# A change to a kernel

A Trainium2 kernel in raw Bass. Each change is traced through the code before it is run; then its result is given, and at the end why.

## The inputs

The reference program's inputs, by name, type and shape:

~~~text
L0_attn_hidden_states: float32 [8, 512, 128]
L0_attn_norm_w: float32 [128]
L0_attn_in_proj_w: float32 [128, 5152]
L0_attn_conv_w: float32 [3072, 4]
L0_attn_conv_b: float32 [3072]
L0_attn_dt_bias: float32 [32]
L0_attn_A_log: float32 [32]
L0_attn_D: float32 [32]
L0_attn_gate_norm_w: float32 [2048]
L0_attn_out_proj_w: float32 [2048, 128]
L0_ffn_ln1_g: float32 [128]
L0_ffn_ln1_b: float32 [128]
L0_ffn_w1: float32 [512, 128]
L0_ffn_b1: float32 [512]
L0_ffn_ln2_g: float32 [512]
L0_ffn_ln2_b: float32 [512]
L0_ffn_w2: float32 [128, 512]
L0_ffn_b2: float32 [128]
~~~

## The kernel

This version passes the check below. Parts that the changes do not touch are left out, as marked.

~~~python
from contextlib import ExitStack
import numpy as np
import concourse.bass as bass
from concourse import mybir
F32 = mybir.dt.float32
F32R = mybir.dt.float32r
BF16 = mybir.dt.bfloat16
ALU = mybir.AluOpType
ACT = mybir.ActivationFunctionType
AX_X = mybir.AxisListType.X
P = 128
NB, S, DM = 8, 512, 128
H, HP, G, NS, KW = 32, 64, 8, 64, 4
DI = H * HP
CH = S // P
NCH = NB * CH
UNITS, R = G // 2, 4
SLOTS = UNITS * R
TILES = 10
CONVS = 6
HID = 512
HT = HID // P
# ... lines 23 to 26 left out
PLAN = [[2], [3, 4], [1, 0], [5]]
TAPS = [[(2, 1), (2, 2), (2, 3)], [(3, 1), (3, 2), (4, 1), (3, 3), (4, 2), (4, 3)],
        [(1, 1), (0, 1), (1, 2), (1, 3), (0, 2), (0, 3)], [(5, 1), (5, 2), (5, 3)]]
CONV_ORDER = [(q, t) for q in range(UNITS) for r in range(R) for t in PLAN[r]]
NCONV = len(CONV_ORDER)
def tap_numbers():
    found, n = {}, 0
    for q in range(UNITS):
        for r in range(R):
            for t, shift in TAPS[r]:
                found[q, t, shift] = n
                n += 1
    return found
TAP = tap_numbers()
NTAP = len(TAP)
# ... lines 42 to 50 stand in the diff
XO_SLOT = LAG_OUT
def back(b, n, lag):
    m = n - lag
    while m < 0:
        b, m = b - 1, m + SLOTS
    if isinstance(b, int) and not 0 <= b < NB:
        return None
    return b, m
def following(b):
    return None if isinstance(b, int) and b + 1 >= NB else b + 1
def misc_plan():
    plan = []
    for q in range(UNITS):
        for r in range(R):
            n = 4 * q + r
# ... lines 66 to 81 left out
MISC = misc_plan()
# ... lines 83 to 89 left out
def proj_position(n, t):
    return PROJ.index((n, t))
# ... lines 92 to 95 left out
def build(nc, hid_in, norm_w, in_w, conv_w, conv_b, dt_bias, a_log, d_skip, gnorm_w, out_w,
          ln1_g, ln1_b, w1, b1, ln2_g, ln2_b, w2, b2, out):
    ctx = ExitStack()
    with ctx:
# ... lines 100 to 103 left out
        def sem(name):
            return ctx.enter_context(nc.semaphore(name))
# ... lines 106 to 113 left out
        w_out = sb("w_out", [P, SLOTS, DM])
# ... lines 115 to 123 left out
        w2x = sb("w2x", [P, HT, WCOL])
        fg1 = sb("fg1", [P, 1])
        fb1 = sb("fb1", [P, 2])
        b1p = sb("b1p", [P, HT])
        b1s = sb("b1s", [P, HT])
        b2row = sb("b2row", [P, DM])
        bias2 = sb("bias2", [P, DM])
        qdiag = sb("qdiag", [P, DM])
# ... lines 132 to 134 left out
        xn_dram = nc.dram_tensor("xn_scratch", (P, NCH, DM), F32, kind="Internal").ap()
        res_dram = nc.dram_tensor("residual_scratch", (P, NCH, DM), F32, kind="Internal").ap()
        x1_dram = nc.dram_tensor("x1_scratch", (P, NCH, DM), F32, kind="Internal").ap()
        xn_hi = sb("xn_hi", [P, 2, S], F32R)
        xn_lo = sb("xn_lo", [P, 2, S], F32R)
        xn_stage = sb("xn_stage", [P, CH, DM])
        r_stage = sb("r_stage", [P, CH, DM])
# ... lines 142 to 163 left out
        bank = [pb(f"bank{i}", [P, S]) for i in range(8)]
        proj_bank, bc_bank, misc_bank, y_bank, out_bank = bank[0:2], bank[2:4], bank[4:6], bank[6], bank[7]
        def x_bank(b):
            return bank[6] if b == 0 else bank[b % 2]
        def tile_bank(b, n, t):
            if isinstance(b, int) and b == 0 and n < R:
                return bank[FIRST_BANKS[CONV_ORDER.index((0, t))]]
# ... lines 171 to 177 left out
        xg = [t.rearrange("p (c d) -> p c d", d=DM) for t in quarter]
# ... lines 179 to 183 left out
        var_eps, root, newton, r1, r2, r12, res_scale, res_bias = (stat[:, 256 + 32 * i:288 + 32 * i] for i in range(8))
        ones_p = stat[:, 512:640]
        da3 = work[:, 4096:5632].bitcast(BF16).rearrange("p (k b i) -> p k b i", k=3, b=NB)
        pr3 = raw_w[:, 2048:3584].bitcast(BF16).rearrange("p (k b i) -> p k b i", k=3, b=NB)
        xn_cm = (sq, rbs)
        w_dt = raw_w2[:, DT0 - 4096:DT0 - 4096 + H]
        prod = raw_w[:, 1024:2048]
        zeros = bt[:, 0, :]
        da_cols, pr_cols = (t[:, :].rearrange("p (c b i) -> p c b i", c=CH, b=NB) for t in (da_parts, pr_parts))
        w_loaded = [sem(f"w_loaded_{q}") for q in range(UNITS)]
        aux_loaded = sem("aux_loaded")
        w2_loaded = sem("w2_loaded")
        wo_loaded = sem("wo_loaded")
        small_loaded = sem("small_loaded")
        x_loaded = [sem(f"x_loaded_{i}") for i in range(4)]
# ... lines 199 to 204 stand in the diff
        wdt_done = sem("wdt_done")
        xn0_t = sem("xn0_t")
        in_stats = sem("in_stats")
        in_aggr = sem("in_aggr")
        rstep_v = sem("rstep_v")
        rstep_a = sem("rstep_a")
        xn_done = sem("xn_done")
        xn_t = sem("xn_t")
        xn_copied = sem("xn_copied")
        resid = sem("resid")
        w_norm = sem("w_norm")
        whi = sem("whi")
        wlo = sem("wlo")
        raw_parts = sem("raw_parts")
        raw_parts_v = sem("raw_parts_v")
# ... lines 220 to 260 left out
        hstep = sem("hstep")
# ... lines 262 to 271 left out
        rbc_copied = sem("rbc_copied")
        normed = sem("normed")
        x1_done = sem("x1_done")
# ... lines 275 to 292 left out
        f_add = sem("f_add")
        f_mm2 = sem("f_mm2")
        f_ms = sem("f_ms")
        f_y = sem("f_y")
        f_hr = sem("f_hr")
        f_out = sem("f_out")
        f_stored = sem("f_stored")
# ... lines 300 to 324 left out
        def raw_t(i):
            return work[:, 1024 * i:1024 * i + 1024].rearrange("p (c d) -> p c d", d=DM)
        qw, qt = conv[:, 0:2, :], conv[:, 2:4, :]
        ones = xn_stage[:, 0, :]
        qs = xn_stage[:, 1, :]
        q_magic = qs[:, 40:41]
        free_h = w_hi[:, 0:UNITS - 1, :, :].rearrange("p q t d -> p (q t d)")
        fhi = [free_h[:, S * k:S * k + S] for k in (0, 1)]
        flo = [free_h[:, S * k:S * k + S] for k in (2, 3)]
        dt_flat = dt_all[:, :, :].rearrange("p c h -> p (c h)")
        homes = [chan[:, 1, :], chan[:, 2, :], dt_flat[:, 0:S], dt_flat[:, S:2 * S], cbs[:, 0, :], cbs[:, 1, :], gate[:, 0, :]]
        fx = [t.rearrange("p (c d) -> p c d", d=DM) for t in homes] + [r_stage[:, :, :]]
        fxn = [t.rearrange("p (c d) -> p c d", d=DM) for t in (chan[:, 5, :], xdt[:, 0, :])]
        g2row, b2beta = chan[:, 3, :], chan[:, 4, :]
        fsq = [[xdt[:, 1, :], xdt[:, 2, :]], [chan[:, 3, :]] * 2, [chan[:, 4, :]] * 2, [cdec[:, 0, :]] * 2]
        fge = lm[:, :, :, :].rearrange("p (k a) b s -> p k (a b) s", k=2)
        fst = xn_stage[:, 2:4, :].rearrange("p c d -> p (c d)")
        bn_x = fst[:, 0:6 * CH].rearrange("p (c k) -> p c k", k=6)
# ... lines 343 to 352 stand in the diff
        def reach(eng, s, value):
            if value > 0:
                eng.wait_ge(s, value)
        def item(i):
            return 0 <= i < NB
        def tile_sources(q):
            found = []
            bsrc = raw_w2[:, P * q:P * q + P]
            csrc = raw_w2[:, G * NS + P * q:G * NS + P * q + P]
            found.append((0, (bsrc, lambda w: w[:, q, 0, :])))
            found.append((1, (csrc, lambda w: w[:, q, 1, :])))
            for t0, at in ((2, X0), (CONVS, Z0)):
                src = raw_w[:, at + 512 * q:at + 512 * q + 512].rearrange("p (a r d) -> p r a d", a=2, r=R)
                found.append((t0, (src, lambda w, t0=t0: w[:, q, t0:t0 + R, :].rearrange("p r (a d) -> p r a d", a=2))))
            return found
        NSMALL = 2 + 2 * UNITS * 2 + 4 + 4
# ... lines 369 to 376 left out
        def _(sp):
# ... lines 378 to 385 left out
            with nc.allow_non_contiguous_dma(reason="small parameters"):
# ... lines 387 to 389 left out
                for a in range(2):
                    half = slice(HP * a, HP * a + HP)
                    for q in range(UNITS):
                        sp.dma_start(cw[half, q, 2:CONVS, :],
                                     conv_w[0:DI].rearrange("(q a r p) k -> q a p r k", q=UNITS, a=2, r=R)[q, a]).then_inc(small_loaded, 16)
                        sp.dma_start(cb_bias[half, q, 2:CONVS],
                                     conv_b[0:DI].rearrange("(q a r p) -> q a p r", q=UNITS, a=2, r=R)[q, a]).then_inc(small_loaded, 16)
                for t, at in ((0, DI), (1, DI + G * NS)):
                    sp.dma_start(cw[:, :, t, :], conv_w[at:at + G * NS].rearrange("(q p) k -> p q k", p=P)).then_inc(small_loaded, 16)
                    sp.dma_start(cb_bias[:, :, t], conv_b[at:at + G * NS].rearrange("(q p) -> p q", p=P)).then_inc(small_loaded, 16)
# ... lines 400 to 412 left out
            with nc.allow_non_contiguous_dma(reason="small parameters"):
                for a in range(2):
                    half = slice(HP * a, HP * a + HP)
                    for q in range(UNITS):
                        sp.dma_start(gnw[half, R * q:R * q + R],
                                     gnorm_w.rearrange("(q a r p) -> q a p r", q=UNITS, a=2, r=R)[q, a]).then_inc(aux_loaded, 16)
                        sp.dma_start(dskip[half, R * q:R * q + R],
# ... lines 420 to 441 left out
            def batch(b):
# ... lines 443 to 446 left out
                if not (isinstance(b, int) and b == 0):
                    sp.wait_ge(x1_done, b)
# ... lines 449 to 456 left out
            sp.dma_start(qw[:, 0, :].rearrange("p (t d) -> p t d", d=DM), w1.rearrange("(t p) d -> p t d", p=P)).then_inc(q_load, 16)
            sp.dma_start(qw[:, 1, :], w2).then_inc(q_load, 16)
            sp.dma_start(b2row[:, :], b2.rearrange("(o h) -> o h", o=1).broadcast_to([P, DM])).then_inc(b2_load, 16)
            def load(i):
                sp.dma_start(fx[i], x1_dram[:, CH * i:CH * i + CH, :]).then_inc(f_loaded[i], 16)
            sp.wait_ge(cdec_done, NB * SLOTS - R)
            sp.wait_ge(skipped, NB * SLOTS - 7)
            load(0)
            load(1)
            sp.wait_ge(skipped, NB * SLOTS - 6)
            sp.dma_start(g2row, ln2_g.rearrange("(o h) -> o h", o=1).broadcast_to([P, HID])).then_inc(rows_load, 16)
            sp.wait_ge(skipped, NB * SLOTS - 5)
            sp.dma_start(b2beta, ln2_b.rearrange("(o h) -> o h", o=1).broadcast_to([P, HID])).then_inc(rows_load, 16)
            sp.wait_ge(xdt_done, 2 * CH * NB * SLOTS)
            load(2)
            load(3)
            sp.wait_ge(m_done, NB * SLOTS)
            load(4)
# ... lines 475 to 484 stand in the diff
            gp.memset(neghalf[:, :], -0.5).then_inc(consts, 1)
            gp.memset(eps_c[:, :], EPS).then_inc(consts, 1)
            gp.memset(zeros, 0.0).then_inc(consts, 1)
            gp.memset(blockones[:, :], 0.0).then_inc(consts, 1)
            gp.wait_ge(consts, 5)
            i4 = ident4[:, :].rearrange("p (c i) -> p c i", c=CH)
            gp.affine_select(out=i4, in_=i4, compare_op=ALU.not_equal, fill=1.0, base=0,
                             pattern=[[0, CH], [-1, P]], channel_multiplier=1).then_inc(ident_done, 1)
            gp.wait_ge(ident_done, 1)
            for a in range(2):
                gp.memset(blockones[HP * a:HP * a + HP, a:a + 1], 1.0).then_inc(consts, 1)
                gp.wait_ge(consts, 6 + a)
            gp.memset(sel[:, :, :], 0.0).then_inc(consts, 1)
            gp.wait_ge(consts, 8)
# ... lines 499 to 517 left out
            def slot(b, n):
# ... lines 519 to 528 left out
                def normalise():
                    if back(b, n, LAG_NORM) is None:
                        return
                    bb, m = back(b, n, LAG_NORM)
                    if b == NB and m >= LATE_M:
                        return
                    v = m // R
                    after(gp, rbc_copied, UNITS, bb, v)
                    after(gp, sq_done, SLOTS, bb, m)
                    gp.tensor_tensor(gated[:, v % 2, m % R, :], gated[:, v % 2, m % R, :], rbs[:, :], ALU.mult).then_inc(normed, 1)
                def decay_product():
                    if back(b, n, LAG_M) is None:
                        return
                    bb, m = back(b, n, LAG_M)
                    mq, mr = divmod(m, R)
                    after(gp, cb_copied, 2 * UNITS, bb, 2 * mq + 1)
                    after(gp, xw_done, NXW * SLOTS, bb, NXW * (m + 1) - 1)
                    gp.tensor_tensor(lm[:, mr, :, :], lm[:, mr, :, :], cbs[:, :, :], ALU.mult).then_inc(m_done, 1)
                def square_sum():
                    if yy is None or yy[1] % R == 0:
                        return
                    bb, m = yy
                    after(gp, sq_done, SLOTS, bb, m)
                    after(gp, ssum_step, 3 * UNITS, bb, 3 * (m // R) + m % R - 2)
                    gp.tensor_tensor(ssum[:, m // R % 2, :], ssum[:, m // R % 2, :], sq[:, :], ALU.add).then_inc(ssum_step, 1)
                def root():
                    if back(b, n, LAG_VAR) is None:
                        return
                    bb, m = back(b, n, LAG_VAR)
                    v = m // R
                    after(gp, var_copied, UNITS, bb, v)
                    after(gp, rexp_done, UNITS, bb, v - 1)
# ... lines 561 to 568 stand in the diff
                    square_sum()
                    decay_product()
                else:
                    normalise()
                    decay_product()
                    square_sum()
            def row_root(i):
                if not item(i):
                    return
                gp.wait_ge(f_xaggr, CH * i + CH)
                gp.tensor_tensor(ve_x, mv_x[:, :, 1], eps_c[:, 0:CH], ALU.add).then_inc(f_xeps, 1)
                gp.wait_ge(f_xeps, i + 1)
                reach(gp, f_xn, CH * i)
                gp.tensor_tensor(r_x, ve_x, neghalf[:, 0:CH], ALU.pow).then_inc(f_xr, 1)
            def hidden_root(i):
# ... lines 584 to 586 left out
                reach(gp, f_out, CH * i)
                gp.tensor_tensor(r_h, ve_h, neghalf[:, 0:CH], ALU.pow).then_inc(f_hr, 1)
            def add_bias(i):
# ... lines 590 to 593 left out
                gp.tensor_tensor(fx[i], fx[i], bias2[:, :].unsqueeze(1).broadcast_to([P, CH, DM]), ALU.add).then_inc(f_xb, 1)
            def add_squares(i):
                if not item(i):
                    return
                total = fsq[0][i % 2]
                gp.wait_ge(f_add_v, i + 1)
                for t in range(2, HT):
                    gp.wait_ge(f_sq, HT * i + t + 1)
                    reach(gp, f_add, (HT - 2) * i + t - 2)
                    gp.tensor_tensor(total, total, fsq[t][0], ALU.add).then_inc(f_add, 1)
# ... lines 604 to 624 left out
        def _(act):
# ... lines 626 to 630 left out
            def raw_copy(b):
# ... lines 632 to 634 left out
                act.activation(xn_cm[b % 2][:, :], bank[b % 2][:, :], ACT.Copy).then_inc(xn_copied, 1)
            def scale_weights(q):
                act.wait_ge(w_loaded[q], 16)
                for at in (X0, Z0):
                    src = raw_w[:, at + 512 * q:at + 512 * q + 512]
# ... lines 640 to 644 left out
            def start_tile(k):
# ... lines 646 to 650 left out
                act.activation(conv_of(0, k), bank[FIRST_BANKS[k]][:, :], ACT.Identity,
# ... lines 652 to 664 left out
            act.activation(xn_hi[:, 0, :], bank[6][:, :], ACT.Copy).then_inc(hi_done, 1)
# ... lines 666 to 691 left out
            for h in range(2):
                act.wait_ge(pr_t, 4 * h + 4)
                act.activation(da3[:, 0, 4 * h:4 * h + 4, 1:P], bank[2 + h][:, :].rearrange("p (b i) -> p b i", i=P)[:, :, 1:P],
# ... lines 695 to 710 left out
            def slot(b, n):
# ... lines 712 to 714 left out
                def weigh():
# ... lines 716 to 722 left out
                    for c in range(CH - 1):
                        for a in range(2):
                            half = slice(HP * a, HP * a + HP)
                            act.activation(xw[:, mr % 2, c, half], xdt[:, mr, P * c + HP * a:P * c + HP * a + HP], ACT.Copy,
                                           scale=lm[:, mr, a, P * c + P - 1:P * c + P]).then_inc(xw_done, 1)
                def convolve():
                    if not real or (b == 0 and n < R):
                        return
                    for t in PLAN[r]:
                        ci = CONV_ORDER.index((q, t))
# ... lines 733 to 736 left out
                def activate(k):
# ... lines 738 to 743 left out
                    i = CONV_ORDER.index((pq, t))
# ... lines 745 to 748 left out
                    elif t == 1:
# ... lines 750 to 753 left out
                def scale_x():
# ... lines 755 to 759 left out
                    for c in range(CH):
                        for a in range(2):
                            at = P * c + HP * a
                            head = 8 * (m // R) + 4 * a + r
                            dt_h = dt_all[:, bass.ds(bb * CH + c, 1), head:head + 1].rearrange("p c h -> p (c h)")
                            act.activation(xdt[:, r, at:at + HP], misc_of("xt", n)[:, at:at + HP], ACT.Copy, scale=dt_h).then_inc(xdt_done, 1)
# ... lines 766 to 817 left out
                def copy_factor():
# ... lines 819 to 827 left out
                    act.activation(rbs[:, :], misc_of("rbc", n), ACT.Copy).then_inc(rbc_copied, 1)
# ... lines 829 to 837 left out
                elif r == 1:
# ... lines 839 to 848 left out
                elif r == 2:
# ... lines 850 to 865 left out
            def gelu(i, t):
                act.wait_ge(f_mm1, HT * i + t + 1)
                if t == 0:
                    act.wait_ge(y_ready, NB * SLOTS - (2 if i == 0 else 0))
                    act.wait_ge(q_b1s, 1)
                    reach(act, f_mm2, i - 1)
                act.activation(fge[:, i % 2, t, :], h_bank[t % 2][:, :], ACT.Gelu, scale=qs[:, 12:13],
                               bias=b1s[:, t:t + 1]).then_inc(f_gelu, 1)
            def hidden_square(i, t):
                act.wait_ge(f_gelu, HT * i + t + 1)
                if t == 0:
                    act.wait_ge(skipped, NB * SLOTS - R)
                    act.wait_ge(q_rows, 2)
                    reach(act, f_mm2, i - 1)
                elif t == 1:
                    reach(act, f_add_v, i)
                else:
                    reach(act, f_add, (HT - 2) * (i - 1) + t - 1)
                act.activation(fsq[t][i % 2], fge[:, i % 2, t, :], ACT.Square).then_inc(f_sq, 1)
            def high_rows(i):
                if not item(i):
                    return
                act.wait_ge(f_t, i + 1)
                reach(act, f_mm1, HT * (i - 1))
                act.activation(fhi[i % 2], bank[0][:, :], ACT.Copy, scale=fg1[:, :]).then_inc(f_hi, 1)
            def step(i):
                gelu(i, 0)
                gelu(i, 1)
                high_rows(i + 1)
# ... lines 895 to 911 left out
                act.activation(w_out[:, k, :], w_out[:, k, :], ACT.Copy, scale=gnw[:, k:k + 1]).then_inc(wo_scaled, 1)
            for n in range(R + 1, SLOTS):
                slot(0, n)
            for b in range(1, NB - 1):
                for n in range(SLOTS):
                    slot(b, n)
            for n in range(SLOTS):
                slot(NB - 1, n)
            for n in range(SLOTS):
                slot(NB, n)
                if n == 1:
                    act.wait_ge(q_load, 32)
                    for k in range(2):
                        act.activation(qt[:, k, :], qw[:, k, :], ACT.Abs, accum_out=qs[:, k:k + 1]).then_inc(q_abs, 1)
                if n == 4:
# ... lines 927 to 939 stand in the diff
                    act.wait_ge(q_t, 2)
                    act.activation(w2x[:, :, 0:DM], bank[3][:, :].rearrange("p (t d) -> p t d", d=DM), ACT.Copy).then_inc(q_copied, 1)
        @block.vector
        def _(dve):
            V = nc.vector
            V.memset(ones_p, 1.0).then_inc(ones_done, 1)
            V.memset(da3[:, :, :, 0:1].rearrange("p k b i -> p (k b) i"), 0.0)
            for i in range(4):
                dve.wait_ge(x_loaded[i], 16)
                for c in range(8):
                    V.bn_stats(bn_in[:, 8 * i + c, :], xg[i][:, c, :]).then_inc(in_stats, 1)
                dve.wait_ge(in_stats, 8 * i + 8)
                for c in range(8):
                    V.bn_aggr(mv_in[:, 8 * i + c, :], bn_in[:, 8 * i + c, :]).then_inc(in_aggr, 1)
            dve.wait_ge(in_aggr, NCH)
# ... lines 955 to 960 left out
            for k, r in enumerate((r1, r2)):
# ... lines 962 to 968 left out
                if k == 0:
                    dve.wait_ge(col_sum, 1)
                    V.scalar_tensor_tensor(out=w_dt, in0=bank[7][:, 0:H], scalar=-1.0 / DM, in1=w_dt,
# ... lines 972 to 979 left out
            def normalise_input(first, last):
                for k in range(first, last):
# ... lines 982 to 986 left out
            V.tensor_tensor(xn_lo[:, 0, :], bank[6][:, :], xn_hi[:, 0, :].bitcast(F32), ALU.subtract).then_inc(lo_done, 1)
# ... lines 988 to 1002 left out
            def slot(b, n):
# ... lines 1004 to 1013 left out
                def conv_tap(t, shift):
                    ci = CONV_ORDER.index((q, t))
# ... lines 1016 to 1022 left out
                def taps(first, last):
                    if real:
                        for t, shift in TAPS[r][first:last]:
                            conv_tap(t, shift)
                def state_step(c):
# ... lines 1028 to 1031 left out
                    if c == 0:
                        after(dve, s_ready, SLOTS, bb, m)
                        after(dve, y_ready, SLOTS, bb, m - 2)
                        V.tensor_copy(hpk[:, m % 2, 0, :], sbank[:, 0:NS]).then_inc(hstep, 1)
                    else:
                        after(dve, hstep, 3 * SLOTS, bb, 3 * m + c - 1)
                        V.scalar_tensor_tensor(out=hpk[:, m % 2, c, :], in0=hpk[:, m % 2, c - 1, :],
                                               scalar=pend[:, m % R, c:c + 1], in1=sbank[:, NS * c:NS * c + NS],
                                               op0=ALU.mult, op1=ALU.add).then_inc(hstep, 1)
# ... lines 1041 to 1045 left out
                def decay_c():
                    bb, m = ssd
                    if m % R == 0:
                        after(dve, silu_done, NCONV, bb, CONV_ORDER.index((m // R, 1)))
# ... lines 1050 to 1059 left out
                def output_rows():
# ... lines 1061 to 1066 left out
                    V.tensor_tensor(xs, out_bank[:, :].rearrange("p (c d) -> p c d", d=DM), xs, ALU.add).then_inc(x1_done, 1)
# ... lines 1068 to 1082 left out
                elif r == 1:
# ... lines 1084 to 1092 left out
                elif r == 2:
# ... lines 1094 to 1112 left out
                if b == NB and n >= LATE_M + LAG_NORM - SLOTS and back(b, n, LAG_NORM) is not None:
                    bb, m = back(b, n, LAG_NORM)
                    v = m // R
                    after(dve, rbc_copied, UNITS, bb, v)
# ... lines 1117 to 1124 left out
            for k in range(2):
                dve.wait_ge(dt_mm, 4 * k + 4)
                V.tensor_tensor(raw3[:, 16 * k:16 * k + 16, :], bank[2 + k][:, :].rearrange("p (c h) -> p c h", h=H),
# ... lines 1128 to 1150 left out
            for h in range(2):
                dve.wait_ge(da_part, h + 1)
                V.tensor_tensor(rest[0][:, 4 * h:4 * h + 4, :], bank[2 + h][:, :].rearrange("p (b i) -> p b i", i=P),
                                da3[:, 0, 4 * h:4 * h + 4, :], ALU.subtract).then_inc(da_rest, 1)
                for b in range(4 * h, 4 * h + 4):
                    V.tensor_tensor_scan(prod[:, P * b:P * b + P], bank[2 + h][:, P * (b % 4):P * (b % 4) + P], zeros[:, :], 1.0,
# ... lines 1157 to 1167 left out
            def row_stats(i):
# ... lines 1169 to 1172 left out
                else:
                    dve.wait_ge(x1_done, NB)
                reach(dve, f_xn, CH * i)
                for c in range(CH + 1):
                    if c > 0:
                        dve.wait_ge(f_xstats, CH * i + c)
                    if c < CH:
                        V.bn_stats(bn_x[:, c, :], fx[i][:, c, :]).then_inc(f_xstats, 1)
                    if c > 0:
                        V.bn_aggr(mv_x[:, c - 1, :], bn_x[:, c - 1, :]).then_inc(f_xaggr, 1)
            def row_normalise(i):
# ... lines 1184 to 1186 left out
                reach(dve, f_t, i - 1)
                if i == 0:
                    dve.wait_ge(skipped, NB * SLOTS - R)
                if i == 1:
                    dve.wait_ge(y_ready, NB * SLOTS - 3)
                for c in range(CH):
                    V.tensor_scalar(fxn[i % 2][:, c, :], fx[i][:, c, :], mv_x[:, c, 0:1], r_x[:, c:c + 1],
                                    ALU.subtract, ALU.mult).then_inc(f_xn, 1)
            def low_rows(i):
                if not item(i):
                    return
                dve.wait_ge(f_hi, i + 1)
                reach(dve, f_mm1, HT * (i - 1))
                V.scalar_tensor_tensor(out=flo[i % 2], in0=bank[0][:, :], scalar=fg1[:, :], in1=fhi[i % 2].bitcast(F32),
                                       op0=ALU.mult, op1=ALU.subtract).then_inc(f_lo, 1)
# ... lines 1202 to 1208 stand in the diff
                V.tensor_tensor(ms_h, ms_h, ms_h, ALU.mult).then_inc(f_ms, 1)
                dve.wait_ge(f_ms, 3 * i + 3)
                for h in range(2):
                    reach(dve, f_hr, i)
                    V.scalar_tensor_tensor(out=ve_h[:, 2 * h:2 * h + 2].unsqueeze(2), in0=squares(i, h), scalar=HID * EPS,
                                           in1=ms_h[:, 2 * h:2 * h + 2].unsqueeze(2), op0=ALU.add, op1=ALU.subtract).then_inc(f_y, 1)
            def results(i):
                if not item(i):
                    return
                dve.wait_ge(f_hr, i + 1)
# ... lines 1219 to 1224 stand in the diff
                if not item(i):
                    return
                dve.wait_ge(f_sq, HT * i + 2)
                V.tensor_tensor(fsq[0][i % 2], fsq[0][i % 2], fsq[1][0], ALU.add).then_inc(f_add_v, 1)
            def step(i):
                hidden_variance(i - 2)
                row_stats(i + 2)
                results(i - 2)
                low_rows(i + 1)
                row_normalise(i + 2)
                first_squares(i)
            for n in range(R, SLOTS):
                if n == R + 2:
                    dve.wait_ge(pr_moved, MOVES)
                slot(0, n)
# ... lines 1240 to 1243 left out
            q_mean, q_scale, q_inv, q_neg, q_gain, q_sum = (qs[:, 4 + 4 * k:6 + 4 * k] for k in (0, 1, 2, 4, 5, 6))
# ... lines 1245 to 1254 left out
            def quantise_first():
                dve.wait_ge(q_tot, 1)
                qchain(V.tensor_scalar(q_mean, bank[0][:, 0:2], 1.0 / (HID * DM), EPS, ALU.mult, ALU.max))
# ... lines 1258 to 1268 left out
            def hidden_bias():
                dve.wait_ge(q_b1, 1)
                V.scalar_tensor_tensor(out=b1s[:, :].unsqueeze(2), in0=bank[3][:, 0:2 * HT].rearrange("p (t k) -> p t k", k=2)[:, :, 0:1],
                                       scalar=q_inv[:, 0:1], in1=b1p[:, :].unsqueeze(2), op0=ALU.mult, op1=ALU.add).then_inc(q_b1s, 1)
            def centre_second():
                dve.wait_ge(q_acc, 2)
                V.memset(w2x[:, :, DM:WCOL], float(HID) ** -0.5)
                qchain(V.tensor_scalar(q_neg, qs[:, 16:18], -1.0 / HID, None, ALU.mult))
                qchain(V.tensor_scalar(q_gain, q_inv, float(HID) ** 0.5, None, ALU.mult))
                V.tensor_scalar(qw[:, 1, :], qw[:, 1, :], q_neg[:, 0:1], q_gain[:, 1:2], ALU.add, ALU.mult).then_inc(q_w2, 1)
                qchain(V.tensor_tensor(q_sum, qs[:, 16:18], q_inv, ALU.mult))
                V.tensor_scalar(qdiag[:, :], ident, q_sum[:, 1:2], None, ALU.mult).then_inc(q_diag, 1)
            for n in range(SLOTS):
                slot(NB - 1, n)
            for n in range(SLOTS):
                slot(NB, n)
                if n == 0:
                    V.memset(ones, 1.0).then_inc(q_ones, 1)
                    V.memset(q_magic, -MAGIC).then_inc(q_ones, 1)
                if n == 1:
                    row_stats(0)
                if n == 3:
                    quantise_first()
                if n == 4:
                    row_normalise(0)
                    row_stats(1)
# ... lines 1295 to 1304 stand in the diff
                    dve.wait_ge(b2_load, 16)
                    V.tensor_tensor(bias2[:, :], bank[4][:, 0:DM], b2row[:, :], ALU.add).then_inc(q_bias2, 1)
                for i in DVE_STEPS.get(n, ()):
                    step(i)
        @block.tensor
        def _(pe):
            MM, TR = nc.tensor.matmul, nc.tensor.transpose
            pe.wait_ge(ident_done, 1)
            def transpose_xn(src, dst):
                for c in range(CH):
                    last = TR(dst[:, P * c:P * c + P], src[:, c, :], ident)
                last.then_inc(xnt_ready, 1)
            def dt_products(b):
                pe.wait_ge(xn_copied, b + 1)
                pe.wait_ge(wdt_done, 1)
                for c in range(CH):
                    at = H * (CH * (b % 4) + c)
                    last = MM(bank[2 + b // 4][:, at:at + H], xn_cm[b % 2][:, P * c:P * c + P], w_dt, start=True, stop=True)
                last.then_inc(dt_mm, 1)
            def misc_free(b, n, kind, k=0):
                at = misc_position(kind, n, k)
                bb = b
                while True:
                    at -= 2
                    if at < 0:
                        at, bb = at + len(MISC), bb - 1
                        if isinstance(bb, int) and bb < 0:
                            return
                    pn, pkind, lag, pk = MISC[at]
# ... lines 1334 to 1342 left out
                elif pkind == "bt":
                    after(pe, bt_copied, UNITS, wb, wm // R)
                elif pkind == "xt":
                    xdt_there(pe, wb, wm)
                elif pkind == "s":
                    after(pe, hstep, 3 * SLOTS, wb, 3 * wm + 2)
                elif pkind == "var":
                    after(pe, var_copied, UNITS, wb, wm // R)
                elif pkind == "rbc":
                    after(pe, rbc_copied, UNITS, wb, wm // R)
# ... lines 1353 to 1368 left out
            def project(b, n, t, who):
# ... lines 1370 to 1381 left out
                MM(out_b, wh, hi, start=True, stop=False)
                MM(out_b, wh, lo, start=False, stop=False)
                MM(out_b, wl, hi, start=False, stop=True).then_inc(z_ready if t == "z" else proj_ready, 1)
            def spread(bb, m, k):
# ... lines 1386 to 1398 left out
                MM(bc_bank[i % 2][:, :].rearrange("p (c i) -> p c i", c=CH), sel[:, m, first:first + P],
                   (pr_cols if k == 2 else da_cols)[:, :, bb, :], start=True, stop=True).then_inc(bc_ready, 1)
            def slot(b, n):
# ... lines 1402 to 1408 left out
                def transposes():
# ... lines 1410 to 1413 left out
                    after(pe, silu_done, NCONV, bb, CONV_ORDER.index((mq, 2 + mr)))
                    misc_free(b, n, "xt")
                    for c in range(CH):
                        last = TR(misc_of("xt", n)[:, P * c:P * c + P], chan[:, chan_of(mq, 2 + mr), P * c:P * c + P], ident)
                    last.then_inc(xt_ready, 1)
# ... lines 1419 to 1422 left out
                def states():
# ... lines 1424 to 1430 left out
                    for c in range(CH - 1):
                        for a in range(2):
                            half = slice(HP * a, HP * a + HP)
                            last = MM(misc_of("s", n)[half, NS * c:NS * c + NS], bt[:, c, half], xw[:, m % 2, c, half],
                                      start=True, stop=True)
                    last.then_inc(s_ready, 1)
                def out_product():
# ... lines 1438 to 1444 left out
                    if m == 0:
                        after(pe, x1_done, 1, bb, -1)
                        pe.wait_ge(wo_scaled, SLOTS)
                    for c in range(CH):
                        tok = slice(P * c, P * c + P)
                        last = MM(out_bank[:, tok], gated[:, (m // R) % 2, m % R, tok], w_out[:, m, :],
                                  start=(m == 0 and c == 0), stop=(m == SLOTS - 1 and c == CH - 1))
                    last.then_inc(out_step, 1)
# ... lines 1453 to 1455 left out
                def y_within():
# ... lines 1457 to 1462 left out
                    for c in range(CH):
                        tok = slice(P * c, P * c + P)
                        for a in range(2):
                            half = slice(HP * a, HP * a + HP)
                            MM(y_bank[half, tok], xdt[:, mr, P * c + HP * a:P * c + HP * a + HP], lm[:, mr, a, tok],
                               start=(c == 0), stop=False)
                def y_states():
# ... lines 1470 to 1473 left out
                    after(pe, hstep, 3 * SLOTS, bb, 3 * m + 2)
                    after(pe, cdec_done, SLOTS, bb, m)
                    for c in range(1, CH):
                        tok = slice(P * c, P * c + P)
                        for a in range(2):
                            half = slice(HP * a, HP * a + HP)
                            last = MM(y_bank[half, tok], hpk[half, m % 2, c - 1, :], cdec[half, mr, tok], start=False, stop=(c == CH - 1))
                    last.then_inc(y_ready, 1)
                def variance():
# ... lines 1483 to 1488 left out
                    for c in range(CH):
                        last = MM(misc_of("var", n)[:, 2 * c:2 * c + 2], ssum[:, v % 2, P * c:P * c + P], blockones[:, :], start=True, stop=True)
                    last.then_inc(var_ready, 1)
                def b_transposes():
# ... lines 1493 to 1495 left out
                    for c in range(CH):
                        last = TR(misc_of("bt", n)[:, P * c:P * c + P], chan[:, 0, P * c:P * c + P], ident)
                    last.then_inc(bt_ready, 1)
# ... lines 1499 to 1501 left out
                def cb_products():
# ... lines 1503 to 1506 left out
                    after(pe, silu_done, NCONV, bb, max(CONV_ORDER.index((v, 0)), CONV_ORDER.index((v, 1))))
                    for a in range(2):
                        misc_free(b, n, "cb", a)
                    for c in range(CH):
                        tok = slice(P * c, P * c + P)
                        for a in range(2):
                            half = slice(HP * a, HP * a + HP)
                            last = MM(misc_of("cb", n, a)[:, tok], chan[half, 0, tok], chan[half, chan_of(v, 1), tok],
                                      start=True, stop=True)
                            if c == CH - 1:
                                last.then_inc(cb_ready, 1)
                def factor_transposes():
# ... lines 1519 to 1524 left out
                    for c in range(CH):
                        last = TR(misc_of("rbc", n)[:, P * c:P * c + P], rexp[:, 2 * c:2 * c + 2, :].rearrange("p a d -> p (a d)"), ident)
                    last.then_inc(rbc_ready, 1)
# ... lines 1528 to 1545 left out
                elif r == 1:
# ... lines 1547 to 1557 left out
                elif r == 2:
# ... lines 1559 to 1579 left out
            def first_product(i, t):
# ... lines 1581 to 1583 left out
                reach(pe, f_gelu, HT * i + t - 1)
# ... lines 1585 to 1588 left out
                MM(h_bank[t % 2][:, :], w, fhi[i % 2], start=True, stop=False)
                MM(h_bank[t % 2][:, :], w, flo[i % 2], start=False, stop=True).then_inc(f_mm1, 1)
            def row_transposes(i):
                if not item(i):
                    return
                pe.wait_ge(f_xn, CH * i + CH)
                reach(pe, f_lo, i)
                if i == 0:
                    pe.wait_ge(q_step, 1)
                for c in range(CH):
                    last = TR(bank[0][:, P * c:P * c + P], fxn[i % 2][:, c, :], ident)
                last.then_inc(f_t, 1)
            def second_product(i, c):
                if not item(i):
                    return
                half = c // 2
                if c == 0:
# ... lines 1606 to 1612 stand in the diff
                        pe.wait_ge(skipped, NB * SLOTS)
                    elif k == 2:
                        pe.wait_ge(q_bias2, 1)
                at = WCOL * (c % 2)
# ... lines 1617 to 1623 stand in the diff
                    return
# ... lines 1625 to 1631 stand in the diff
                row_transposes(i + 1)
                second_product(i - 1, 0)
                first_product(i, 2)
                second_product(i - 1, 1)
                first_product(i, 3)
# ... lines 1637 to 1642 stand in the diff
                    pe.wait_ge(xn_copied, b - 1)
                for c in range(CH):
                    last = TR(bank[b % 2][:, P * c:P * c + P], xg[b // 2][:, CH * (b % 2) + c, :], ident)
                last.then_inc(xn_t, 1)
            raw_transposes(0)
            raw_transposes(1)
            pe.wait_ge(w_norm, 1)
            pe.wait_ge(ones_done, 1)
            MM(bank[7][:, 0:H], ones_p, w_dt, start=True, stop=True).then_inc(col_sum, 1)
            for b in range(2, NB):
                raw_transposes(b)
                dt_products(b - 2)
                if b == 6:
                    pe.wait_ge(xn_done, CH)
                    for c in range(CH):
                        last = TR(bank[6][:, P * c:P * c + P], raw_t(0)[:, c, :], ident)
                    last.then_inc(xn0_t, 1)
# ... lines 1660 to 1667 left out
            for b in range(NB):
                last = TR(bank[2 + b // 4][:, P * (b % 4):P * (b % 4) + P], wk[4][:, P * b:P * b + P], ident).then_inc(pr_t, 1)
# ... lines 1670 to 1679 left out
            for n in range(SLOTS):
                slot(NB, n)
                if n == 2:
# ... lines 1683 to 1685 left out
                    MM(bank[0][:, 0:2], ones, qs[:, 0:2], start=True, stop=True).then_inc(q_tot, 1)
                if n == 4:
                    pe.wait_ge(q_one, 1)
                    pe.wait_ge(cdec_done, NB * SLOTS)
                    for t in range(HT):
                        last = TR(bank[2][:, P * t:P * t + P], qt[:, 0, P * t:P * t + P], ident)
                    last.then_inc(q_t, 1)
                if n == 5:
                    pe.wait_ge(q_copied, 1)
                    for t in range(HT):
                        last = MM(bank[3][:, 2 * t:2 * t + 2], w1q[:, P * t:P * t + P].bitcast(F32), fb1[:, :], start=True, stop=True)
                    last.then_inc(q_b1, 1)
                if n == 6:
                    row_transposes(0)
                for i in PE_STEPS.get(n, ()):
                    step(i)
                if n == 6:
                    pe.wait_ge(q_w2, 1)
                    pe.wait_ge(q_b1s, 1)
                    for t in range(HT):
                        last = TR(bank[3][:, P * t:P * t + P], qw[:, 1, P * t:P * t + P], ident)
                    last.then_inc(q_t, 1)
# ... lines 1708 to 1713 stand in the diff
        "L0_ffn_b2"]
def kernel(**inputs):
    import concourse.bacc as _bacc
    from concourse.bass_utils import run_bass_kernel_spmd as _run
    nc = _bacc.Bacc("TRN2", target_bir_lowering=False, num_devices=1)
    arrays, args = {}, []
    for name in _INS:
        a = np.ascontiguousarray(inputs[name])
        arrays[f"in_{name}"] = a
        args.append(nc.dram_tensor(f"in_{name}", a.shape, mybir.dt.from_np(a.dtype), kind="ExternalInput").ap())
    out = nc.dram_tensor("out_tokens", (NB, S, DM), F32, kind="ExternalOutput").ap()
    build(nc, *args, out)
    r = _run(nc, [arrays], core_ids=[0])
    return r.results[0]["out_tokens"]
~~~

## The check

Each version is built for the chip and then run in the instruction-level simulator with its race detector on. The run must end, and the outputs must be finite and agree with the reference within bounds. A version can fail by a data race, a semaphore race, a deadlock, NaN or inf, wrong values, a read of memory that it has not written, or a refusal by the build. The simulator fills memory that was never written with NaN and refuses most reads of bytes that still belong to an earlier tile. The race detector takes semaphore waits and drains, with what follows from them, as order. Queue order serves between TensorE's matmuls and transposes, except in the row-tile case below; on another engine it does not order a compute instruction's write after an earlier compute instruction's read, whatever the distance. It also counts as data races, when nothing orders them, two engines on one PSUM bank and 32-partition quadrant, reads included; two matmuls from different row tiles of one tiling mode into one bank and quadrant; and two Pool instructions in which different Q7 cores both read or both write the same 16 partitions, the cores being counted from each operand's start partition. A wait on an engine's compute instruction covers its earlier compute instructions. Most reads of SBUF or PSUM bytes last written under another tensor's name are refused, padding included.

## Change 1, to the kernel above

~~~diff
--- before.py
+++ after.py
@@ -42,9 +42,10 @@
 LAG_SSD, LAG_M, LAG_STATE, LAG_Y, LAG_SUM, LAG_VAR, LAG_FACTOR, LAG_NORM, LAG_OUT = 4, 5, 6, 7, 8, 12, 13, 14, 15
 NXW = 2 * (CH - 1)
 LATE_M = SLOTS - 8
-PE_STEPS = {6: (0,), 8: (1,), 10: (2,), 14: (3,), 15: (4, 5, 6, 7, 8)}
+PE_STEPS = {6: (0,), 8: (1,), 10: (2,), 14: (3,), 15: (4, 5, 6, 7)}
 ACT_STEPS = {7: (0,), 8: (1,), 13: (2,), 14: (3,), 15: (4, 5, 6, 7)}
 DVE_STEPS = {7: (0,), 8: (1,), 13: (2,), 14: (3,), 15: (4, 5, 6, 7, 8, 9)}
+RESULT_BANKS = [3, 6, 4] * 3 + [7, 5, 3, 6, 4, 7, 5]
 POOL_STEPS = {7: (0,), 8: (1,), 13: (2,), 14: (3,), 15: (4, 5, 6, 7, 8, 9)}
 WCOL = DM + 2
 XN_SLOT = 7
@@ -199,6 +200,8 @@
         consts = sem("consts")
         ident_done = sem("ident_done")
         sel_done = sem("sel_done")
+        f_tail = sem("f_tail")
+        gelu_there = sem("gelu_there")
         ones_done = sem("ones_done")
         warm = sem("warm")
         col_sum = sem("col_sum")
@@ -343,10 +346,12 @@
         mv_x = fst[:, 32:32 + 2 * CH].rearrange("p (c k) -> p c k", k=2)
         ve_x, r_x = fst[:, 48:48 + CH], fst[:, 64:64 + CH]
         ms_h, ve_h, r_h = fst[:, 128:128 + CH], fst[:, 144:144 + CH], fst[:, 160:160 + CH]
-        h_bank, res_bank = (bank[1], bank[2]), (bank[3], bank[6], bank[4])
+        h_bank = (bank[1], bank[2])
         def result_bank(i, half):
-            return res_bank[(2 * i + half) % 3]
+            return bank[RESULT_BANKS[2 * i + half]]
         def sums(i, half):
+            if i == NB - 1:
+                return result_bank(i, half)[:, 2 * WCOL + 4:2 * WCOL + 8].rearrange("p (c k) -> p c k", k=2)[:, :, 0:1]
             return result_bank(i, half)[:, 0:2 * WCOL].rearrange("p (c k) -> p c k", k=WCOL)[:, :, DM:DM + 1]
         def squares(i, half):
             return result_bank(i, half)[:, 2 * WCOL:2 * WCOL + 4].rearrange("p (c k) -> p c k", k=2)[:, :, 0:1]
@@ -475,10 +480,14 @@
             load(5)
             sp.wait_ge(gated_done, NB * SLOTS - 3)
             load(6)
-            for i in range(NB):
+            for i in range(NB - 1):
                 sp.wait_ge(f_out, CH * i + CH)
                 sp.dma_start(out[i].rearrange("(c p) d -> p c d", p=P), fx[i]).then_inc(f_stored, 16)
-            sp.wait_ge(f_stored, 16 * NB)
+            for h in range(2):
+                sp.wait_ge(f_out, CH * (NB - 1) + 2 * h + 2)
+                sp.dma_start(out[NB - 1].rearrange("(c p) d -> p c d", p=P)[:, 2 * h:2 * h + 2, :],
+                             fx[NB - 1][:, 2 * h:2 * h + 2, :]).then_inc(f_stored, 16)
+            sp.wait_ge(f_stored, 16 * (NB + 1))
         @block.gpsimd
         def _(gp):
             gp.memset(ident4[:, :], 0.0).then_inc(consts, 1)
@@ -561,8 +570,12 @@
                     gp.tensor_tensor(rtok[:, :], vtok[:, :], neghalf[:, 0:2 * CH], ALU.pow).then_inc(rstd_done, 1)
                 gate_product()
                 if r == 0:
-                    decay_product()
-                    normalise()
+                    if b == NB:
+                        normalise()
+                        decay_product()
+                    else:
+                        decay_product()
+                        normalise()
                     root()
                 elif r == 3:
                     normalise()
@@ -927,13 +940,14 @@
                     act.wait_ge(q_t, 1)
                     act.wait_ge(q_ones, 2)
                     act.activation(w1q[:, :], bank[2][:, :], ACT.Identity, bias=q_magic).then_inc(q_copied, 1)
+                if n == 5:
+                    act.activation(qs[:, 42:43], q_magic, ACT.Gelu).then_inc(gelu_there, 1)
                 if n == 6:
+                    high_rows(0)
                     for k in range(2):
                         act.wait_ge(q_rows, k + 1)
                         act.activation(qw[:, 0, :], (qw[:, 1, :], qt[:, 1, :])[k], ACT.Copy, accum_out=qs[:, 16 + k:17 + k]).then_inc(q_acc, 1)
                         act.wait_ge(q_acc, k + 1)
-                if n == 7:
-                    high_rows(0)
                 for i in ACT_STEPS.get(n, ()):
                     step(i)
                 if n == 7:
@@ -1202,7 +1216,10 @@
             def hidden_variance(i):
                 if not item(i):
                     return
-                dve.wait_ge(f_mm2, i + 1)
+                if i < NB - 1:
+                    dve.wait_ge(f_mm2, i + 1)
+                else:
+                    dve.wait_ge(f_tail, 1)
                 for h in range(2):
                     V.tensor_copy(ms_h[:, 2 * h:2 * h + 2].unsqueeze(2), sums(i, h)).then_inc(f_ms, 1)
                 dve.wait_ge(f_ms, 3 * i + 2)
@@ -1219,6 +1236,8 @@
                 dve.wait_ge(f_xb, i + 1)
                 for c in range(CH):
                     at = WCOL * (c % 2)
+                    if i == NB - 1 and c >= 2:
+                        dve.wait_ge(f_tail, c)
                     V.scalar_tensor_tensor(out=fx[i][:, c, :], in0=result_bank(i, c // 2)[:, at:at + DM], scalar=r_h[:, c:c + 1],
                                            in1=fx[i][:, c, :], op0=ALU.mult, op1=ALU.add).then_inc(f_out, 1)
             def first_squares(i):
@@ -1295,10 +1314,10 @@
                 if n == 5:
                     quantise_second()
                 if n == 6:
+                    low_rows(0)
+                    hidden_bias()
                     row_normalise(1)
-                    hidden_bias()
                 if n == 7:
-                    low_rows(0)
                     centre_second()
                 if n == 8:
                     dve.wait_ge(q_const, 1)
@@ -1606,7 +1625,14 @@
                     pe.wait_ge(f_gelu, HT * i + HT)
                 if c % 2 == 0:
                     k = 2 * i + half
-                    reach(pe, f_out, 2 * (k - 3) + 2)
+                    users = [j for j in range(k) if RESULT_BANKS[j] == RESULT_BANKS[k]]
+                    if users:
+                        pe.wait_ge(f_out, 2 * users[-1] + 2)
+                    elif RESULT_BANKS[k] == 7:
+                        pe.wait_ge(x1_done, NB)
+                    elif RESULT_BANKS[k] == 5:
+                        pe.wait_ge(rbc_copied, NB * UNITS)
+                        pe.wait_ge(hstep, 3 * NB * SLOTS)
                     if k == 0:
                         pe.wait_ge(q_copied, 2)
                     elif k == 1:
@@ -1617,7 +1643,10 @@
                 for t in range(HT):
                     last = MM(result_bank(i, half)[:, at:at + WCOL], fge[:, i % 2, t, P * c:P * c + P], w2x[:, t, :],
                               start=(t == 0), stop=(t == HT - 1))
-                if c == CH - 1:
+                if i == NB - 1:
+                    if c >= 2:
+                        last.then_inc(f_tail, 1)
+                elif c == CH - 1:
                     last.then_inc(f_mm2, 1)
             def square_sums(i):
                 if not item(i):
@@ -1625,7 +1654,8 @@
                 pe.wait_ge(f_add, (HT - 2) * (i + 1))
                 for c in range(CH):
                     at = 2 * WCOL + 2 * (c % 2)
-                    MM(result_bank(i, c // 2)[:, at:at + 2], fsq[0][i % 2][:, P * c:P * c + P], ones[:, 0:2], start=True, stop=True)
+                    last = MM(result_bank(i, c // 2)[:, at:at + 2], fsq[0][i % 2][:, P * c:P * c + P], ones[:, 0:2], start=True, stop=True)
+                return last
             def step(i):
                 first_product(i, 0)
                 first_product(i, 1)
@@ -1637,6 +1667,19 @@
                 second_product(i - 1, 2)
                 square_sums(i - 1)
                 second_product(i - 1, 3)
+            def last_item():
+                i = NB - 1
+                second_product(i, 0)
+                second_product(i, 1)
+                pe.wait_ge(f_out, 2 * RESULT_BANKS.index(RESULT_BANKS[2 * i + 1], 9) + 2)
+                for c in range(CH):
+                    at = 2 * WCOL + 4 + 2 * (c % 2)
+                    for t in range(HT):
+                        MM(result_bank(i, c // 2)[:, at:at + 2], fge[:, i % 2, t, P * c:P * c + P], w2x[:, t, DM:WCOL],
+                           start=(t == 0), stop=(t == HT - 1))
+                square_sums(i).then_inc(f_tail, 1)
+                second_product(i, 2)
+                second_product(i, 3)
             def raw_transposes(b):
                 pe.wait_ge(x_loaded[b // 2], 16)
                 if b >= 2:
@@ -1708,6 +1751,7 @@
                     pe.wait_ge(q_diag, 1)
                     pe.wait_ge(hstep, 3 * NB * SLOTS)
                     MM(bank[4][:, 0:DM], ones, qdiag[:, :], start=True, stop=True).then_inc(q_const, 1)
+            last_item()
 _INS = ["L0_attn_hidden_states", "L0_attn_norm_w", "L0_attn_in_proj_w", "L0_attn_conv_w", "L0_attn_conv_b",
         "L0_attn_dt_bias", "L0_attn_A_log", "L0_attn_D", "L0_attn_gate_norm_w", "L0_attn_out_proj_w",
         "L0_ffn_ln1_g", "L0_ffn_ln1_b", "L0_ffn_w1", "L0_ffn_b1", "L0_ffn_ln2_g", "L0_ffn_ln2_b", "L0_ffn_w2",
~~~

### Trace

1. The hunks in order.
   - Constants: `PE_STEPS[15]` loses 8, and `RESULT_BANKS` is new with 9+7 = 16 entries.
   - Semaphores `f_tail` and `gelu_there` are new.
   - `result_bank` reads the list. `sums(7, h)` moves to columns 264..267.
   - SP stores item 7 in two halves, and its final wait is 16*(NB+1).
   - Pool swaps `normalise` and `decay_product` for r == 0 in batch NB.
   - ACT gets a dummy Gelu into `qs[:, 42:43]`, and `high_rows(0)` moves from n=7 to n=6.
   - DVE: `hidden_variance(7)` waits `f_tail` 1, `results(7)` waits `f_tail` c for c >= 2, and `low_rows(0)` moves to n=6.
   - PE: new bank-reuse waits, `f_tail` increments for item 7, `square_sums` returns its last matmul, and `last_item` is new.

2. Bank list by k = 2i+half: 0:3, 1:6, 2:4, 3:3, 4:6, 5:4, 6:3, 7:6, 8:4, 9:7, 10:5, 11:3, 12:6, 13:4, 14:7, 15:5. Is each reuse guarded? For k=3 the user is k=0, so the wait is `f_out` 2, as before. k=11 waits for user 6 (14), k=12 for 7 (16), k=13 for 8 (18), k=14 for 9 (20), k=15 for 10 (22). `results` increments `f_out` once per chunk, so 2j+2 covers half j. These counts are right, and k <= 8 keeps the old values.

3. First uses. k=9 takes bank 7 after `x1_done` NB, whose increment sits on the last DVE read of `out_bank`. k=10 takes bank 5 (`misc_bank[1]`) after the last `rbc_copied` on ACT and the last `hstep` on DVE. A wait on an engine's compute instruction covers its earlier compute instructions. The bodies of the cb and var copies are left out, so their place against those increments is not settled here. Nothing printed contradicts the order.

4. Stores. Seven full stores plus two halves make 9 increments of 16 = 144 = 16*(NB+1). The halves wait `f_out` 30 and 32, which are chunks 0-1 and 2-3 of item 7. Consistent.

5. Pool swap. `normalise` at n=0 of batch NB takes m = 0-14+16 = 2, v=0. Its factor is needed already by m=0 at slot 14, so `rbc_copied` for v=0 does not depend on the current `decay_product`. n=4 gives m=6, v=1, whose factor m=4 already needed at n=2. At n=8 and n=12, m is 10 and 14, both >= LATE_M = 8, so the call returns. `m_done` of lag 5 serves `y_within`, two slots later. No cycle shows.

6. Dummy Gelu. It reads `q_magic`, columns 40:41. ACT waited `q_ones` 2 at n=4, so the value is written. Column 42 lies outside the printed users (0:2, 4:30, 40). The input -MAGIC is finite, and the result is read by no printed line.

7. `high_rows(0)` at n=6. It waits `f_t` 1, which PE raises in `row_transposes(0)` at its own n=6, after `q_step` 1 and `f_xn` 4 (DVE at n=4). DVE's `low_rows(0)` waits `f_hi` 1, then `hidden_bias` waits `q_b1` from PE n=5, then `row_normalise(1)` runs. PE's `row_transposes(1)` in step 0 needs `f_xn` 8 and `f_lo` 1, both coming from DVE n=6. The `y_ready` wait of NB*SLOTS-3 concerns m=12, issued at PE slot n=12+7-16=3. The chain moves forward and does not close on itself.

8. Does the tail progress? `last_item` runs after PE's n=15 steps. `f_gelu` 32 comes from ACT step 7. `f_out` 20 and 22 come from `results(5)` in DVE step 7, which needs `f_mm2` 6 from PE step 6. `f_add` 16 comes from `add_squares(7)`. `f_tail` 1 comes from `square_sums(7)`, then 2 and 3 from chunks 2 and 3. Only PE increments it, in order. No deadlock and no ambiguous wait.

9. Columns and flags of the tail. Product columns are 0:130 and 130:260, squares 260:264, early sums 264:268, all within 512. Each group opens with `start=True` and closes before the next opens. The Trainium skill's PSUM page says such a start clears bits and not data, so the finished sums survive the later start of `second_product(7, 2)` in bank 5. The early sums in bank 5 also come after `f_out` 22: index(5, 9) is 10, giving 2*10+2 = 22. The values are sound.

10. Is any engine on bank 5 while PE writes it? `last_item` issues `square_sums(i).then_inc(f_tail, 1)` and then `second_product(i, 2)`. In that call c=2 and k=15, so the only wait is `pe.wait_ge(f_out, 22)`, already satisfied; the `c == 0` wait does not apply. PE then writes bank 5, columns 0:130, on all 128 partitions.

11. On DVE, `hidden_variance(7)` passes `dve.wait_ge(f_tail, 1)` and runs `V.tensor_copy(ms_h[...], sums(i, h))`. For h=1, `result_bank(7, 1)` is bank 5, columns 264..267. Later `squares(7, 1)` reads bank 5, columns 260..263. Does PE wait for either read? No wait on `f_ms`, `f_y` or on `f_out` above 22 exists in `last_item` or in `second_product`. Does DVE wait for PE's chunk products first? `f_tail` 1 precedes them. The PE write and the DVE reads are therefore unordered both ways.

12. The columns differ, but the Trainium skill's PSUM page says that two engines on one bank and quadrant collide whichever addresses they touch, and that ordering must be by bank and quadrant. The check counts this as a data race.

13. A second instance: `results(7)` waits `f_tail` 2 for c=2 and reads bank 5, columns 0:128, while `second_product(7, 3)` writes columns 130:260 of bank 5 with no wait. Before the change neither pair existed, since DVE waited `f_mm2`, raised on chunk 3, before touching either bank of an item. Bank 7 is clean: PE writes it last in `square_sums(7)`, at or before `f_tail` 1.

14. Weighing. The waits count out, the stores match and the arithmetic holds. The certain fault is bank 5 in the tail: DVE reads of sums and squares against PE's chunk 2 and 3 products, with no ordering on any schedule. The forecast is a data race reported as a PSUM bank conflict; the unseen misc-bank copies are only a minor further risk of the same kind.

Verdict before the run: it fails with a data race (chance of passing: 4 in 100).

### Result

The version failed with a data race.

~~~text
PsumBankConflict: PSUM bank conflict (core 0): DVE READ(bank5) and the earlier PE WRITE(bank5) both use PSUM bank 5, partitions 0-31, and nothing orders them: the earlier instruction is PE instruction #5959 and engine DVE is only synchronized with PE instructions through #5951.
Prior Instruction I-19834 :  PE Matmult out=[dt.float32@bank5_set+130:[[512, 128], [1, 130]]] in=[dt.float32@w2x_set+390:[[520, 128], [1, 130]], dt.float32@lm_set+3968:[[4096, 128], [1, 128]]] start_tensor_calc=False stop_tensor_calc=True tile_size=(128, 128) tile_position=(0, 0)  update:S[f_tail]++1
Current Instruction I-11425 : DVE TensorCopy out=[dt.float32@xn_stage_set+386:[[512, 128], [1, 2]]] in=[dt.float32@bank5_set+264:[[512, 128], [2, 2]]]  update:S[f_ms]++1
~~~

## Trying a fix

Steps 11 and 13 found it: DVE's copy from `bank5_set+264` waits only through PE #5951, `square_sums(7)`; #5959 is chunk 3's last product. Item 7's sums and squares need bank 7, idle after `f_tail` 1, and chunks 2 and 3 must wait for `f_tail` 3.

~~~diff
--- before.py
+++ after.py
@@ -352,7 +352,11 @@
         def sums(i, half):
             if i == NB - 1:
-                return result_bank(i, half)[:, 2 * WCOL + 4:2 * WCOL + 8].rearrange("p (c k) -> p c k", k=2)[:, :, 0:1]
+                at = 2 * WCOL + 4 + 8 * half
+                return result_bank(i, 0)[:, at:at + 4].rearrange("p (c k) -> p c k", k=2)[:, :, 0:1]
             return result_bank(i, half)[:, 0:2 * WCOL].rearrange("p (c k) -> p c k", k=WCOL)[:, :, DM:DM + 1]
         def squares(i, half):
+            if i == NB - 1:
+                at = 2 * WCOL + 8 * half
+                return result_bank(i, 0)[:, at:at + 4].rearrange("p (c k) -> p c k", k=2)[:, :, 0:1]
             return result_bank(i, half)[:, 2 * WCOL:2 * WCOL + 4].rearrange("p (c k) -> p c k", k=2)[:, :, 0:1]
         def reach(eng, s, value):
@@ -1238,5 +1242,5 @@
                     at = WCOL * (c % 2)
                     if i == NB - 1 and c >= 2:
-                        dve.wait_ge(f_tail, c)
+                        dve.wait_ge(f_tail, 3)
                     V.scalar_tensor_tensor(out=fx[i][:, c, :], in0=result_bank(i, c // 2)[:, at:at + DM], scalar=r_h[:, c:c + 1],
                                            in1=fx[i][:, c, :], op0=ALU.mult, op1=ALU.add).then_inc(f_out, 1)
@@ -1654,6 +1658,6 @@
                 pe.wait_ge(f_add, (HT - 2) * (i + 1))
                 for c in range(CH):
-                    at = 2 * WCOL + 2 * (c % 2)
-                    last = MM(result_bank(i, c // 2)[:, at:at + 2], fsq[0][i % 2][:, P * c:P * c + P], ones[:, 0:2], start=True, stop=True)
+                    at = 2 * WCOL + 2 * (c % 2) + (8 * (c // 2) if i == NB - 1 else 0)
+                    last = MM(result_bank(i, 0 if i == NB - 1 else c // 2)[:, at:at + 2], fsq[0][i % 2][:, P * c:P * c + P], ones[:, 0:2], start=True, stop=True)
                 return last
             def step(i):
@@ -1672,9 +1676,8 @@
                 second_product(i, 0)
                 second_product(i, 1)
-                pe.wait_ge(f_out, 2 * RESULT_BANKS.index(RESULT_BANKS[2 * i + 1], 9) + 2)
                 for c in range(CH):
-                    at = 2 * WCOL + 4 + 2 * (c % 2)
+                    at = 2 * WCOL + 4 + 2 * (c % 2) + 8 * (c // 2)
                     for t in range(HT):
-                        MM(result_bank(i, c // 2)[:, at:at + 2], fge[:, i % 2, t, P * c:P * c + P], w2x[:, t, DM:WCOL],
+                        MM(result_bank(i, 0)[:, at:at + 2], fge[:, i % 2, t, P * c:P * c + P], w2x[:, t, DM:WCOL],
                            start=(t == 0), stop=(t == HT - 1))
                 square_sums(i).then_inc(f_tail, 1)
~~~

DVE then reads only bank 7 until `f_tail` 3, while PE writes only bank 5 after `f_tail` 1. Bank 7 holds columns up to 276 of 512, and each group closes before the next opens. The dropped early wait is repeated by `second_product(7, 2)`, which still waits for `f_out` 22. The column arithmetic on the PE and DVE sides must match, and it does. A later fault hidden by this stop is the remaining, small risk. Chance of passing: 90 in 100.

The patched version passed the check.

The run confirms the patched version in the simulator; it was not run on a chip. The patch cures the fault. It gives up the overlap of DVE's chunk 2 result with PE's chunk 3 product, which sending chunk 3 to an idle bank such as `h_bank[1]` would keep. "need bank 7" is too strong: `h_bank[0]` would also hold the sums and squares. No run tested the move and the `f_tail` 3 wait apart.

## Why change 1 failed

The deciding rule is in the Trainium skill's PSUM page: two engines may not use one bank and quadrant together, even at disjoint columns. Before the change, `dve.wait_ge(f_mm2, i + 1)` came after an item's last product, so both its banks were finished. By that page, overlapping accesses on a chip raise `PSUM_COLLISION`, and a colliding read mostly returns wrong data.

The trace in hindsight. The forecast before the run was right, and by the real cause: steps 10 to 12 decided it. Step 8 is false in "`f_out` 20 and 22 come from `results(5)`": each `results(i)` raises `f_out` from 4i+1 to 4i+4, so 20 is the last of `results(4)` and only 22 comes from `results(5)`. The absence of deadlock stands. Step 13's second pair is not named by the message but follows from the same lines; the patched version orders it by the wait for `f_tail` 3. Steps 3 and 5 leaned on left-out bodies. The patched version keeps the `RESULT_BANKS` reuse waits, the split stores and the Pool swap.

To carry over. When a completion wait is split so that a reader may start before the producer's last matmuls, list the PSUM banks those later matmuls write and compare them, by bank and quadrant rather than by column, with every bank the released reader touches before a later wait of its own covers those matmuls.
